# A change to a kernel

A Trainium2 kernel in Tile for eight cores. Each change is traced through the code before it is run; then its result is given, and at the end why.

## The inputs

From the reference program:

~~~python
kernel_name = 'mk_macaron_d1_jaxref_r4_876934'
~~~

The reference program's inputs, by name, type and shape, before any split over the cores:

~~~text
L0_attn_x: bfloat16 [2, 2048, 256]
L0_attn_W1_q: bfloat16 [512, 64]
L0_attn_W2_q: bfloat16 [512, 64]
L0_attn_W1_k: bfloat16 [256, 64]
L0_attn_W2_k: bfloat16 [256, 64]
L0_attn_W_v: bfloat16 [256, 256]
L0_attn_b_v: bfloat16 [256]
L0_attn_W_o: bfloat16 [256, 256]
L0_attn_b_o: bfloat16 [256]
L0_ffn_gate_w: bfloat16 [16, 256]
L0_ffn_gate_b: bfloat16 [16]
L0_ffn_We1: bfloat16 [16, 256, 128]
L0_ffn_be1: bfloat16 [16, 128]
L0_ffn_We2: bfloat16 [16, 128, 256]
L0_ffn_be2: bfloat16 [16, 256]
L0_ffn_We3: bfloat16 [16, 256, 128]
L0_ffn_be3: bfloat16 [16, 128]
L0_ffn_ws1: bfloat16 [256, 256]
L0_ffn_bs1: bfloat16 [256]
L0_ffn_ws2: bfloat16 [256, 256]
L0_ffn_bs2: bfloat16 [256]
L0_ffn_ws3: bfloat16 [256, 256]
L0_ffn_bs3: bfloat16 [256]
~~~

## The kernel

This version passes the check below. Parts that the changes do not touch are left out, as marked.

~~~python
import numpy as np
import ml_dtypes
import concourse.bass as bass
import concourse.tile as tile
# ... lines 5 to 10 stand in the diff
ET = mybir.EngineType
PAIRS = [(0, 1), (0, 2), (0, 3), (1, 2), (1, 3), (2, 3)]
JSIGN = [1, -1, 1, 1, -1, 1]
GROUPS8 = [list(range(8))]
C0, C1 = 272, 256
def input_shard_spec():
    return {"L0_attn_x": ("core_a", None, None)}
def head_of(g, cq):
    jp, ip = g // 2, g % 2
# ... lines 20 to 31 stand in the diff
            for i in range(4):
                for cc in range(6):
                    a, b = PAIRS[5 - cc if perm else cc]
                    roles = [(0, a), (1, b), (0, b), (1, a)]
                    if perm and JSIGN[cc] < 0:
# ... lines 37 to 48 stand in the diff
        f[:, i] = ((q >= 6 * i) & (q < 6 * i + 6)) * 6.0 ** -0.5
    f[:, 4:8] = 1.0
    f[:, 4] = 0.0
    f[:, 8] = q == 24
    f[:, 9] = 1e-5
    f[:, 10] = 0.5 * 17 * np.log(2.0)
    f[:, 11:15] = row[:, None] == 32 * np.arange(4)[None, :] + 16
    f[:, 16:144] = np.eye(128)
    return bf.astype(ml_dtypes.bfloat16), f
class K:
    def __init__(self, tc, ins, outs, ctx):
# ... lines 60 to 66 left out
        P = lambda name, bufs, **kw: ctx.enter_context(tc.tile_pool(name=name, bufs=bufs, **kw))
        self.cst = P("cst", 1)
        self.wk = P("wk", 2)
        self.exq = P("exq", 4)
        self.ps = P("ps", 2, space=bass.MemoryType.PSUM)
    def psA(self):
        return self.ps.tile([128, 2, 512], F32, name="A", tag="A", bufs=2)
    def psO(self):
        return self.ps.tile([128, 512], F32, name="O", tag="O", bufs=1)
    def psM(self, dt=F32):
        return self.ps.tile([128, 512 if dt == F32 else 1024], dt, name="M", tag="M", bufs=3)
    def load(self):
# ... lines 79 to 81 left out
        cb_d = nc.inline_tensor(bfn, name="cstb_dram")
        cf_d = nc.inline_tensor(fn, name="cstf_dram")
        self.xc = c.tile([128, 4, 256], BF, name="xc")
        self.xh = c.tile([128, 256], BF, name="xh")
        nc.vector.memset(self.xh[:], 0.0)
        x4 = x[0].rearrange("(T m r i) d -> T r m i d", m=4, r=4, i=32)
        ld = lambda eng, T: eng.dma_start(out=self.xc[:, T, :], in_=x4[T, bass.ds(r, 1)].rearrange("o m i d -> (o m) i d"))
        ld(nc.sync, 0)
        ld(nc.scalar, 1)
        nc.sync.dma_start(
            out=self.xh[1:16, :],
            in_=x[0, 127:127 + 15 * 128, :].rearrange("(m t) d -> m t d", t=128)[:, bass.ds(r * 32, 1), :].rearrange("m o d -> m (o d)"),
        )
        nc.scalar.dma_start(out=self.xh[0:1, :], in_=x[0][bass.ds((r * 32 + 127) % 128, 1), :])
# ... lines 96 to 112 stand in the diff
        nc.sync.dma_start(out=self.bst[0:16, :], in_=I["ffn_be1"][:, :])
# ... lines 114 to 120 stand in the diff
            for h in range(2):
                nc.gpsimd.dma_start(out=self.wnat[:, h, :, 64 * s:64 * s + 64],
                                    in_=I[f"attn_{nm}_q"][256 * h:256 * h + 256].rearrange("(p k) e -> p k e", k=2))
        self.wo = c.tile([128, 2, 256], BF, name="wo")
        nc.gpsimd.dma_start(out=self.wo[:], in_=I["attn_W_o"].rearrange("(k p) e -> p k e", k=2))
        self.ws1 = c.tile([128, 2, 256], BF, name="ws1")
        self.ws3 = c.tile([128, 2, 256], BF, name="ws3")
        self.ws2 = c.tile([128, 2, 256], BF, name="ws2")
        nc.sync.dma_start(out=self.ws1[:], in_=I["ffn_ws1"].rearrange("(p k) i -> p k i", k=2))
        nc.sync.dma_start(out=self.ws3[:], in_=I["ffn_ws3"].rearrange("(p k) i -> p k i", k=2))
        self.w1, self.w3, self.w2 = [], [], []
        for q in range(4):
            for nm, lst in (("1", self.w1), ("3", self.w3)):
                t = c.tile([128, 4, 2, 128], BF, name=f"w{nm}_{q}")
                nc.sync.dma_start(out=t[:], in_=I["ffn_We" + nm][4 * q:4 * q + 4].rearrange("e (p k) i -> p e k i", k=2))
                lst.append(t)
# ... lines 137 to 140 left out
            self.w2.append(t)
        self.be2a = c.tile([128, 256], BF, name="be2a")
        nc.vector.memset(self.be2a[:], 0.0)
        nc.sync.dma_start(out=self.be2a[0:16, :], in_=I["ffn_be2"][:, :])
        nc.sync.dma_start(out=self.be2a[16:17, :], in_=I["ffn_bs2"].rearrange("(o d) -> o d", o=1))
        self.wv = c.tile([128, 2, 256], BF, name="wv")
        nc.sync.dma_start(out=self.wv[:], in_=I["attn_W_v"].rearrange("(p k) e -> p k e", k=2))
        self.bv = c.tile([128, 2, 1], BF, name="bv")
        nc.sync.dma_start(out=self.bv[:], in_=I["attn_b_v"].rearrange("(k p o) -> p k o", k=2, o=1))
        self.bo = c.tile([128, 2], BF, name="bo")
        nc.sync.dma_start(out=self.bo[:], in_=I["attn_b_o"].rearrange("(p k) -> p k", k=2))
# ... lines 152 to 164 stand in the diff
            nc.gpsimd.memset(va[:], 0.0)
            nc.gpsimd.memset(va[:, :, :, 16:17], 1.0)
            self.va.append(va)
        nc.gpsimd.memset(self.cbt[1][:], 0.0)
        nc.gpsimd.memset(self.cbt[1][:, :, 16:17], 1.0)
    def prep_ffn(self):
        nc, c = self.nc, self.cst
        self.gT = c.tile([128, 2, 16], BF, name="gT")
        pt = self.psM(BF)
        for k in range(2):
            nc.tensor.transpose(pt[:, 16 * k:16 * k + 16], self.gnat[:, k::2], self.ident[0:16, 0:16])
        nc.vector.tensor_copy(self.gT[:].rearrange("p k e -> p (k e)"), pt[:, 0:32])
        pt = self.psM(BF)
        nc.tensor.transpose(pt[:, 0:36], self.bst[:, :], self.ident[0:36, 0:36])
        self.bias = c.tile([128, 36], F32, name="bias")
        nc.vector.tensor_copy(self.bias[:], pt[:, 0:36])
        self.mask = c.tile([128, 32], BF, name="mask")
        nc.vector.tensor_copy(self.mask[:], self.tri[:, bass.ds(self.r * 32, 32)])
        self.hm = c.tile([128, 1], F32, name="hm")
# ... lines 184 to 207 stand in the diff
                nc.tensor.matmul(pt[:, kc:kc + 1], lhsT=self.wo[:, hc, kc::2], rhs=self.bv[:, hc, :],
# ... lines 209 to 228 stand in the diff
        xt = c.tile([128, 5, 256], BF, name="l1x")
        for t in range(5):
            nc.vector.tensor_scalar(xt[:, t, :], src[t], rs[:, t:t + 1], nb[:, t:t + 1], ALU.mult, ALU.add)
        for dst, get in ((self.xn1, lambda t: xt[:, t, :]), (self.xT, lambda t: src[t])):
            for t in range(5):
                w = 16 if t == 0 else 128
                o = 0 if t == 0 else 128 * t - 112
                pt = self.psM(BF)
                for k in range(2):
# ... lines 238 to 268 stand in the diff
        if n % 128:
            starts = [0] + starts
        NT = len(starts)
        if bg:
            yield
        lg = self.psM()
        for ti, s in enumerate(starts):
            for k in range(2):
                nc.tensor.matmul(lg[:, 16 * ti:16 * ti + 16], lhsT=xn(k)[:, s:s + 128], rhs=self.gT[:, k, :],
                                 start=(ti == 0 and k == 0), stop=(k == 1), skip_group_check=True)
        T = lambda nm_, *sh: wk.tile([128, NT, *sh], F32, name=nm_, tag=f"{nm_}{NT}", bufs=1)
        V = nc.vector
        b16 = lambda ap: ap.unsqueeze(2).broadcast_to([128, NT, 16])
        lg3 = lg[:, 0:16 * NT].rearrange("p (t e) -> p t e", e=16)
        mx = T("g_mx")
        V.reduce_max(mx[:], lg3, axis=AX)
        ex = T("g_ex", 16)
        V.tensor_tensor(ex[:], lg3, b16(mx[:]), ALU.subtract)
        if bg:
            yield
            yield
        nc.scalar.activation(ex[:], ex[:], AF.Exp)
        sm = T("g_sm")
        V.reduce_sum(sm[:], ex[:], axis=AX)
        V.reciprocal(sm[:], sm[:])
        pr = T("g_pr", 16)
        V.tensor_tensor(pr[:], ex[:], b16(sm[:]), ALU.mult)
        sc = T("g_sc", 16)
        V.tensor_tensor(sc[:], pr[:], self.gb[:].unsqueeze(1).broadcast_to([128, NT, 16]), ALU.add)
# ... lines 298 to 300 left out
        V.tensor_tensor(m2, s2[:, :, :, 0], s2[:, :, :, 1], ALU.max)
        V.tensor_tensor(a2, s2[:, :, :, 0], s2[:, :, :, 1], ALU.add)
        t1 = T("g_t1", 4)[:].rearrange("p t g -> p (t g)")
        gs = T("g_gs", 4)[:].rearrange("p t g -> p (t g)")
        V.tensor_tensor(t1, m2[:, :, 0], m2[:, :, 1], ALU.add)
        V.tensor_tensor(gs, a2[:, :, 0], a2[:, :, 1], ALU.max)
        V.tensor_tensor(gs, gs, t1, ALU.max)
# ... lines 308 to 310 left out
        V.tensor_tensor(M[:], g2[:, :, :, 0], g2[:, :, :, 1], ALU.max)
        V.tensor_tensor(mm[:], g2[:, :, :, 0], g2[:, :, :, 1], ALU.min)
        th = T("g_th")
        th2 = T("g_th2")
        V.tensor_tensor(th[:], M[:, :, 0], M[:, :, 1], ALU.min)
        V.tensor_tensor(th2[:], mm[:, :, 0], mm[:, :, 1], ALU.max)
        V.tensor_tensor(th[:], th[:], th2[:], ALU.max)
        kp = T("g_kp", 4)
        V.tensor_tensor(kp[:], gs.rearrange("p (t g) -> p t g", g=4), th[:].unsqueeze(2).broadcast_to([128, NT, 4]), ALU.is_ge)
        V.tensor_scalar(kp[:], kp[:], -1.0, 1e30, ALU.add, ALU.mult)
        sc4 = sc[:].rearrange("p t (g f) -> p (t g) f", f=4)
        V.tensor_tensor(sc4, sc4, kp[:].rearrange("p t g -> p (t g)").unsqueeze(2).broadcast_to([128, NT * 4, 4]), ALU.add)
        t8 = T("g_t8", 8)
        for ti in range(NT):
            V.max(t8[:, ti, :], sc[:, ti, :])
        V.tensor_tensor(sc[:], sc[:], t8[:, :, 1:2].broadcast_to([128, NT, 16]), ALU.is_ge)
        V.tensor_tensor(cbt[:, 0:NT, 0:16], sc[:], pr[:], ALU.mult)
        if bg:
            for _ in range(4):
                yield
        cT = self.cst.tile([128, n], BF, name=f"cT{nm}")
        pt = self.psM(BF)
        for ti, s in enumerate(starts):
            nc.tensor.transpose(pt[:, 128 * ti:128 * ti + 128], cbt[:, ti, :], self.ident)
        h = n % 128
        if h:
            V.tensor_copy(cT[:, 0:h], pt[:, 0:h])
        V.tensor_copy(cT[:, h:n], pt[:, 128 * NT - (n - h):128 * NT])
        cdr = nc.dram_tensor(f"cdr{nm}", [16, n], BF)
        nc.sync.dma_start(out=cdr[:, :], in_=cT[0:16, :])
        parts = [(C0, 528)] if n == 528 else [(0, n)]
        self.cB = [None] if n == 528 else []
        for a, b in parts:
            cB = self.cst.tile([128, 16 * 272], BF, name=f"cB{nm}_{a}", tag="cB0" if nm == "g2" or (nm == "g1" and a == 0) else "cB1")
            cB = cB[:, 0:16 * (b - a)].rearrange("p (e t) -> p e t", e=16)
            nc.sync.dma_start(out=cB, in_=cdr[:, a:b].unsqueeze(0).broadcast_to([128, 16, b - a]))
            self.cB.append(cB)
        self.cT = cT
    def experts(self, e):
        if e < 16:
            q, f = e // 4, e % 4
            return (lambda k: self.w1[q][:, f, k, :], lambda k: self.w3[q][:, f, k, :], lambda k: self.w2[q][:, f, k::2],
                    self.bias[:, e:e + 1], self.bias[:, 16 + e:17 + e])
        s = e - 16
# ... lines 355 to 363 stand in the diff
        W2 = self.experts(e)[2]
        for k in range(2):
            self.nc.tensor.matmul(y[k], lhsT=W2(k), rhs=g, start=first and (k == 0 or not shared), stop=False, skip_group_check=True)
    def w2_end(self, y, cT):
        for k in range(2):
# ... lines 369 to 395 stand in the diff
                    nc.scalar.copy(cs, cp[:, 0:n])
                    nc.vector.tensor_tensor(w, w, cs, ALU.mult)
                else:
                    nc.vector.tensor_tensor(w, w, cB[:, e, :], ALU.mult)
            gs.append((e, w))
            if i >= LAG:
                self.w2_mm(y, shared, *gs[i - LAG][:1], gs[i - LAG][0] == 16, gs[i - LAG][1])
            yield
        for e, w in gs[18 - LAG:]:
            self.w2_mm(y, shared, e, e == 16, w)
        self.w2_end(y, cT)
        self.y = y
    def fb_h(self, xn, cB, wide):
# ... lines 409 to 414 left out
        for i, e in enumerate(self.ORDER):
            W1, W3, _, b1, b3 = self.experts(e)
            if wide:
                if i % 2 == 0:
                    t = self.psA()
                h = t[:, i % 2, :]
            else:
                h = self.psM()[:]
            for hi, W in ((0, W1), (1, W3)):
                for k in range(2):
                    nc.tensor.matmul(h[:, 256 * hi:256 * hi + n], lhsT=W(k), rhs=xn(k), start=(k == 0 and hi == 0),
                                     stop=(k == 1), skip_group_check=True)
            if wide:
                nc.scalar.activation(H1[:, i, :], h[:, 0:n], AF.Identity, bias=b1)
            else:
                nc.vector.tensor_scalar(H1[:, i, :], h[:, 0:n], b1, None, ALU.add)
            if e < 16:
                nc.vector.scalar_tensor_tensor(H3[:, i, :], h[:, 256:256 + n], b3, cB[:, e, :], ALU.add, ALU.mult)
            else:
                nc.vector.tensor_scalar(H3[:, i, :], h[:, 256:256 + n], b3, None, ALU.add)
            yield
    def fb_silu(self):
        nc = self.nc
        H1, H3 = self.H13
        self.tab(True)
        for a in range(0, 18, 9):
            nc.scalar.activation(H1[:, a:a + 9, :], H1[:, a:a + 9, :], AF.Silu)
        self.tab(False)
        for a in range(0, 18, 3):
# ... lines 444 to 450 stand in the diff
                yield
        self.w2_end(y, cT)
        self.y = y
    def resid(self, y, x, n, nm, bg=False):
        nc = self.nc
        x2 = self.cst.tile([128, 2, n], F32, name=nm)
# ... lines 457 to 468 stand in the diff
        for hi in range(2):
            p = self.psM()
            for half in range(2):
                a = 0
                for (Wt, xs) in srcs:
                    for k in range(2):
                        nc.tensor.matmul(p[:, 256 * half:256 * half + 256], lhsT=Wt[:, k, 2 * hi + half, :], rhs=xs(k),
# ... lines 476 to 520 stand in the diff
        if c == 0:
            self.halo = self.cst.tile([128, 2, 16], BF, name="halo")
            nc.vector.tensor_copy(self.halo[:], xn[:, :, 0:16])
# ... lines 524 to 536 stand in the diff
        kT = self.cst.tile([128, 8, 4, 32], BF, name=f"kT{c}")
        xa = self.cst.tile([128, 2, 8, 4, 32], BF, name=f"xa{c}", tag="xa")
        src = recv[:, bass.ds(self.b4, 4), :]
        nc.vector.tensor_scalar(kT[:], src[:, :, 0:256].rearrange("p r (m i) -> p m r i", i=32), self.e24, None, ALU.add)
        for k in range(2):
            nc.vector.tensor_copy(xa[:, k], src[:, :, 256 + 256 * k:512 + 256 * k].rearrange("p r (m i) -> p m r i", i=32))
        va = self.va[c]
        for mp in range(4):
            pv = self.psM()
            for mi in range(2):
                for k in range(2):
                    nc.tensor.matmul(pv[:, 256 * mi:256 * mi + 256], lhsT=xa[:, k, 2 * mp + mi].rearrange("p r i -> p (r i)"), rhs=self.wv[:, k, :],
                                     start=(k == 0 and mi == 0), stop=(k == 1), skip_group_check=True)
            nc.vector.tensor_copy(va[:, 2 * mp:2 * mp + 2, :, 0:16], pv[:].rearrange("p (m h d) -> p m h d", m=2, d=16))
        return kT
    def attn(self, c):
        nc, wk = self.nc, self.wk
        qp = self.qp[c]
# ... lines 555 to 558 left out
        steps = [(g, ms) for gp in range(2) for part in (packs[:d], packs[d:]) for g in (2 * gp, 2 * gp + 1) for ms in part]
        N = len(steps)
        Ss, Ps, Os = {}, {}, {}
        def widths(ms):
            o = 0
            for m in ms:
                q0 = max(0, 32 * (m - d))
                yield m, q0, 256 - q0, o
                o += 256 - q0
        def scores(i):
            g, ms = steps[i]
            jp, ip = g // 2, g % 2
            S = Ss[i] = self.psA()
            for m, q0, n, o in widths(ms):
                for jj in range(2):
                    j = 2 * jp + jj
                    nc.tensor.matmul(S[:, jj, 2 * o:2 * o + 2 * n].rearrange("p (a q) -> p a q", a=2),
                                     lhsT=self.kT[m // 8][32 * j:32 * j + 32, m % 8].rearrange("p r i -> p (r i)"),
                                     rhs=qp[32 * j:32 * j + 32, 2 * ip:2 * ip + 2, q0:256], start=True, stop=True)
        def expo(i):
            g, ms = steps[i]
            S = Ss.pop(i)
            w = 2 * sum(n for _, _, n, _ in widths(ms))
            P = Ps[i] = self.exq.tile([128, 2, 512], BF, name="P", tag="P")
            nc.scalar.activation(P[:, :, 0:w], S[:, :, 0:w], AF.Exp)
            for m, q0, n, o in widths(ms):
                if m >= d:
                    pv = P[:, :, 2 * o:2 * o + 2 * n].rearrange("p a (b q) -> p a b q", b=2)[:, :, :, 0:32]
                    nc.vector.tensor_tensor(pv, pv, self.mask[:].unsqueeze(1).unsqueeze(1).broadcast_to([128, 2, 2, 32]), ALU.min)
        def pv(i):
            g, ms = steps[i]
            P = Ps.pop(i)
            if ms is packs[0] and g % 2 == 0:
                Os[0] = self.psO()
            O = Os[0][:, 256 * (g % 2):256 * (g % 2) + 256]
            for m, q0, n, o in widths(ms):
                for cq in range(4):
                    nc.tensor.matmul(O[32 * cq:32 * cq + 32, q0:256], lhsT=self.va[m // 8][:, m % 8, head_of(g, cq), :],
                                     rhs=P[:, cq // 2, 2 * o + n * (cq % 2):2 * o + n * (cq % 2) + n],
                                     start=(m == 0 and g % 2 == 0), stop=(ms is packs[-1] and m == ms[-1]),
                                     tile_position=(0, 32 * cq), skip_group_check=True)
            if ms is packs[-1]:
                Ob = wk.tile([128, 256], F32, name="Ob", tag="Ob")
                nc.vector.tensor_copy(Ob[:], O)
                todo.append(lambda: den(g, Ob))
        def den(g, Ob):
            db = self.psM()
            for t in range(2):
                nc.tensor.matmul(db[:, 256 + 4 * t:260 + 4 * t], lhsT=Ob[:, 128 * t:128 * t + 128], rhs=self.dsel,
                                 start=(t == 0), stop=True, skip_group_check=True)
            rd = wk.tile([128, 8], F32, name="rd", tag="rd")
            nc.vector.reciprocal(rd[:], db[:, 256:264])
            rb = wk.tile([128, 256], F32, name="rb", tag="rb", bufs=1)
            nc.vector.tensor_copy(rb[:].rearrange("p (t d) -> p t d", d=32), rd[:].unsqueeze(2).broadcast_to([128, 8, 32]))
            todo.append(lambda: norm(g, Ob, db, rb))
        def norm(g, Ob, db, rb):
            for t in range(2):
                nc.tensor.matmul(db[:, 128 * t:128 * t + 128], lhsT=rb[:, 128 * t:128 * t + 128],
                                 rhs=self.identf, start=False, stop=True, skip_group_check=True)
            nc.vector.tensor_tensor(at[:, g, :], Ob[:], db[:, 0:256], ALU.mult)
# ... lines 619 to 621 left out
        for i in range(N):
# ... lines 623 to 629 left out
            yield
        pv(N - 1)
        while todo:
            todo.pop(0)()
    def out_proj(self, c, at, x2):
        nc = self.nc
        h = 16 if c == 0 else 0
        x3 = self.cst.tile([128, 2, 256], F32, name=f"x3_{c}")
        for k in range(2):
            po = self.psM()
            for g in range(4):
                nc.tensor.matmul(po[:, 0:256], lhsT=self.wop[:, g, k::2], rhs=at[:, g, :], start=(g == 0), stop=(g == 3))
            nc.vector.scalar_tensor_tensor(x3[:, k, :], po[:, 0:256], self.bot[:, k:k + 1], x2[:, k, h:h + 256], ALU.add, ALU.add)
        xb = self.wk.tile([128, 2 * 272], BF, name="r_b", tag="r_b")[:, 0:512].rearrange("p (k t) -> p k t", k=2)
        nc.vector.tensor_copy(xb, x3[:])
        return x3, xb
    def finish(self, c, y, x3):
        nc, tc = self.nc, self.tc
        x4 = self.wk.tile([128, 2, 256], BF, name="x4", tag="x4", bufs=1)
        for k in range(2):
            nc.vector.scalar_tensor_tensor(x4[:, k, :], y[k], 0.5, x3[:, k, :], ALU.mult, ALU.add)
        yield
        ob = self.cst.tile([128, 2, 128, 2], BF, name=f"ob{c}")
        pt = self.psM(BF)
        for t in range(2):
            for k in range(2):
                nc.tensor.transpose(pt[:, 256 * t + 128 * k:256 * t + 128 * k + 128], x4[:, k, 128 * t:128 * t + 128], self.ident)
        for t in range(2):
            nc.vector.tensor_copy(ob[:, t].rearrange("p d k -> p k d"), pt[:, 256 * t:256 * t + 256].rearrange("p (k d) -> p k d", k=2))
        ev = self.cst.tile([128, 6144], BF, name=f"ev{c}", tag="r0" if c else "r1")[:, 0:4096].rearrange("p (s f) -> p s f", s=8)
        obf = ob[:].rearrange("p t d k -> p (t d k)")
        with tc.collective(replica_groups=GROUPS8, shared_outs=[ev], sems=1) as cc:
            (s,) = cc.sems
            cc.remote_dma_broadcast_einops(ev, obf, remote_sem=s, repeat="R p f -> S p R f")
            cc.wait_inc(s, 16, acquire=[ev])
        o6 = self.out.rearrange("b (t m r i) d -> t b m i r d", t=4, m=4, r=4, i=32)
        for b in range(2):
            for t in range(2):
# ... lines 668 to 686 stand in the diff
        for _ in range(5):
            yield
        yield from self.fb_h(lambda k: xn[:, k, :], cB, False)
        yield
        yield
        self.fb_silu()
        yield
        yield
        yield
        yield from self.fb_w2(cT[:])
        yield
        yield from self.finish(0, self.y, x3)
    @staticmethod
    def drain(gen):
        for _ in gen:
            pass
    def run(self):
        nc, tc = self.nc, self.tc
        self.qp, self.kT, self.x2 = {}, {}, {}
        with tc.manual_schedule(engines={ET.Activation, ET.PE}):
            self.load()
            self.body()
# ... lines 709 to 742 stand in the diff
        self.drain(self.ffn_direct(lambda k: xn[:, k, :], 256, self.cT[:], self.cB[0], late=True))
        self.drain(self.finish(1, self.y, x3))
def kernel(tc, ins, outs):
    import contextlib
    with contextlib.ExitStack() as ctx:
        K(tc, ins, outs, ctx).run()
~~~

## The check

Each version is built for the chip and then run in the instruction-level simulator with its race detector on. The run must end, and the outputs must be finite and agree with the reference within bounds. A version can fail by a data race, a semaphore race, a deadlock, NaN or inf, wrong values, a read of memory that it has not written, or a refusal by the build. The simulator fills memory that was never written with NaN and refuses most reads of bytes that still belong to an earlier tile. Tile gives a tile its slot at its first write; tiles of one tag take their slots in the order in which the code first writes them, while other ready work may be reordered; a deadlock over slots is found when the kernel is built.

## Change 1, to the kernel above

~~~diff
--- before.py
+++ after.py
@@ -5,6 +5,7 @@
 from concourse import mybir
 BF = mybir.dt.bfloat16
 F32 = mybir.dt.float32
+I32 = mybir.dt.int32
 AF = mybir.ActivationFunctionType
 ALU = mybir.AluOpType
 AX = mybir.AxisListType.X
@@ -20,12 +21,13 @@
     jj, ii = cq // 2, cq % 2
     return 4 * (2 * jp + jj) + 2 * ip + ii
 def const_tables():
-    bf = np.zeros((128, 128 * 3 + 1024 + 256), np.float32)
+    bf = np.zeros((128, 400 + 1024 + 256), np.float32)
     bf[:, 0:128] = np.eye(128)
     row = np.arange(128)
     grp = np.where(row % 32 < 24, (row // 32) * 4 + (row % 32) // 6, -1 - row)
-    bf[:, 128:256] = (grp[:, None] == grp[None, :]) * (grp[:, None] >= 0)
-    bf[:, 256:384] = np.where(row[None, :] >= row[:, None], 3.0e38, 0.0)
+    bf[:, 128:144] = grp[:, None] == np.arange(16)[None, :]
+    bf[:, 144:272] = 1.0 / 256.0
+    bf[:, 272:400] = np.where(row[None, :] >= row[:, None], 3.0e38, 0.0)
     for wk, perm in ((0, False), (1, True)):
         sel = np.zeros((128, 4, 128), np.float32)
         for j in range(4):
@@ -37,12 +39,12 @@
                         roles = roles[2:] + roles[:2]
                     for ty, (s, f) in enumerate(roles):
                         sel[64 * s + 16 * j + 4 * i + f, ty, 32 * j + 6 * i + cc] = 1.0
-        bf[:, 384 + 512 * wk:896 + 512 * wk] = sel.reshape(128, 512)
+        bf[:, 400 + 512 * wk:912 + 512 * wk] = sel.reshape(128, 512)
     for ip in range(2):
         for cq in range(4):
             for d in range(16):
                 src = 16 * (4 * (cq // 2) + 2 * ip + cq % 2) + d
-                bf[src, 1408 + 128 * ip + 32 * cq + d] = 1.0
+                bf[src, 1424 + 128 * ip + 32 * cq + d] = 1.0
     f = np.zeros((128, 144), np.float32)
     q = row % 32
     for i in range(4):
@@ -96,17 +98,17 @@
         ld(nc.sync, 2)
         ld(nc.scalar, 3)
         self.tab(False)
-        cb = c.tile([128, 1664], BF, name="cstb")
+        cb = c.tile([128, 1680], BF, name="cstb")
         cf = c.tile([128, 144], F32, name="cstf")
-        nc.gpsimd.dma_start(out=cb[:, 0:384], in_=cb_d[:, 0:384])
+        nc.gpsimd.dma_start(out=cb[:, 0:400], in_=cb_d[:, 0:400])
         nc.gpsimd.dma_start(out=cf[:], in_=cf_d[:, :])
         self.gnat = c.tile([16, 256], BF, name="gnat")
         nc.scalar.dma_start(out=self.gnat[:], in_=I["ffn_gate_w"][:, :])
         self.gb = c.tile([128, 16], BF, name="gb")
         nc.scalar.dma_start(out=self.gb[:], in_=I["ffn_gate_b"].rearrange("(o e) -> o e", o=1).broadcast_to([128, 16]))
-        self.ident, self.G, self.tri = cb[:, 0:128], cb[:, 128:256], cb[:, 256:384]
-        self.selq, self.selk = cb[:, 384:896], cb[:, 896:1408]
-        self.selo = [cb[:, 1408:1536], cb[:, 1536:1664]]
+        self.ident, self.GH, self.ones, self.tri = cb[:, 0:128], cb[:, 128:144], cb[:, 144:272], cb[:, 272:400]
+        self.selq, self.selk = cb[:, 400:912], cb[:, 912:1424]
+        self.selo = [cb[:, 1424:1552], cb[:, 1552:1680]]
         self.im, self.hm4, self.e24 = cf[:, 0:4], cf[:, 4:8], cf[:, 8:9]
         self.eps, self.lnsc, self.dsel, self.identf = cf[:, 9:10], cf[:, 10:11], cf[:, 11:15], cf[:, 16:144]
         self.bst = c.tile([36, 128], BF, name="bst")
@@ -114,7 +116,7 @@
         nc.sync.dma_start(out=self.bst[16:32, :], in_=I["ffn_be3"][:, :])
         nc.gpsimd.dma_start(out=self.bst[32:34, :], in_=I["ffn_bs1"].rearrange("(s i) -> s i", s=2))
         nc.gpsimd.dma_start(out=self.bst[34:36, :], in_=I["ffn_bs3"].rearrange("(s i) -> s i", s=2))
-        nc.gpsimd.dma_start(out=cb[:, 384:1664], in_=cb_d[:, 384:1664])
+        nc.gpsimd.dma_start(out=cb[:, 400:1680], in_=cb_d[:, 400:1680])
         self.wnat = c.tile([128, 3, 2, 128], BF, name="wnat")
         for s, nm in ((0, "W1"), (1, "W2")):
             nc.gpsimd.dma_start(out=self.wnat[:, 2, :, 64 * s:64 * s + 64], in_=I[f"attn_{nm}_k"].rearrange("(p k) e -> p k e", k=2))
@@ -152,13 +154,13 @@
         self.cbt = [c.tile([128, 5, 128], BF, name=f"cbt{w}") for w in range(2)]
         self.warm = c.tile([128, 512], BF, name="warm")
         nc.vector.memset(self.warm[:], 0.0)
-        self.ones = c.tile([128, 128], BF, name="ones")
-        nc.vector.memset(self.ones[:], 1.0 / 256.0)
         nc.vector.memset(self.cbt[0][:], 0.0)
         nc.vector.memset(self.cbt[0][:, :, 16:17], 1.0)
-        for i in range(16):
-            wp = self.psA()
-            nc.tensor.matmul(wp[:, 0, 0:512], lhsT=self.ones[:], rhs=self.warm[:], start=True, stop=True)
+        self.rbk = [c.tile([128, 2, 128], F32, name=f"rbk{w}") for w in range(2)]
+        for w in range(2):
+            nc.vector.memset(self.rbk[w][:], 0.0)
+        for i in range(12):
+            self.dummy(self.psA()[:, 0, :])
         self.va = []
         for ch in range(2):
             va = c.tile([128, 8, 16, 32], BF, name=f"va{ch}")
@@ -184,24 +186,29 @@
         nc.vector.tensor_copy(self.hm[:], self.hm4[:, bass.ds(self.r, 1)])
     def prep_attn(self):
         nc, c = self.nc, self.cst
-        self.W = []
-        for w in range(3):
+        self.W = {}
+        for w in (2, 0, 1):
             Wt = c.tile([128, 2, 4, 128], BF, name=f"Wext{w}")
             pt = self.psM(BF)
             for k in range(2):
                 nc.tensor.transpose(pt[:, 128 * k:128 * k + 128], self.wnat[:, w, k, :], self.ident)
             nt = self.wk.tile([128, 256], BF, name="natT", tag="natT")
-            nc.scalar.copy(nt[:], pt[:, 0:256])
+            nc.vector.tensor_copy(nt[:], pt[:, 0:256])
+            yield
             for k in range(2):
                 pm = self.psM()
                 nc.tensor.matmul(pm[:], lhsT=nt[:, 128 * k:128 * k + 128], rhs=self.selk if w == 2 else self.selq, start=True, stop=True)
-                nc.scalar.copy(Wt[:, k].rearrange("p a b -> p (a b)"), pm[:])
-            self.W.append(Wt)
+                (nc.scalar.copy if k else nc.vector.tensor_copy)(Wt[:, k].rearrange("p a b -> p (a b)"), pm[:])
+                yield
+            self.W[w] = Wt
         self.wop = c.tile([128, 4, 256], BF, name="wop")
-        for g in range(4):
+        for gp in range(2):
             pm = self.psM()
-            nc.tensor.matmul(pm[:, 0:256], lhsT=self.selo[g % 2], rhs=self.wo[:, g // 2, :], start=True, stop=True)
-            nc.scalar.copy(self.wop[:, g, :], pm[:, 0:256])
+            for ip in range(2):
+                nc.tensor.matmul(pm[:, 256 * ip:256 * ip + 256], lhsT=self.selo[ip], rhs=self.wo[:, gp, :],
+                                 start=(ip == 0), stop=True, skip_group_check=True)
+            nc.scalar.copy(self.wop[:, 2 * gp:2 * gp + 2, :], pm[:].rearrange("p (a b) -> p a b", a=2))
+            yield
         pt = self.psM()
         for kc in range(2):
             for hc in range(2):
@@ -209,20 +216,34 @@
                                  start=(hc == 0), stop=(hc == 1))
         self.bot = c.tile([128, 2], F32, name="bot")
         nc.vector.tensor_tensor(self.bot[:], pt[:, 0:2], self.bo[:], ALU.add)
+    def dummy(self, dst):
+        self.nc.tensor.matmul(dst, lhsT=self.warm[:, 0:128], rhs=self.warm[:], start=True, stop=True, skip_group_check=True)
+    def rsqrt(self, x, w):
+        V = self.nc.vector
+        y = self.wk.tile([128, w], F32, name="rs_y", tag=f"rs_y{w}")
+        t = self.wk.tile([128, w], F32, name="rs_t", tag=f"rs_t{w}")
+        V.tensor_scalar(y[:].bitcast(I32), x[:].bitcast(I32), 1, None, ALU.logical_shift_right)
+        V.tensor_scalar(y[:].bitcast(I32), y[:].bitcast(I32), -1, 0x5F3759DF, ALU.mult, ALU.add)
+        for _ in range(2):
+            V.tensor_tensor(t[:], y[:], y[:], ALU.mult)
+            V.tensor_tensor(t[:], t[:], x[:], ALU.mult)
+            V.tensor_scalar(t[:], t[:], -0.5, 1.5, ALU.mult, ALU.add)
+            V.tensor_tensor(y[:], y[:], t[:], ALU.mult)
+        return y
     def tab(self, silu):
-        self.nc.scalar.preload_act_table_set("silu_and_others" if silu else "natural_log_exp_and_others")
+        self.nc.scalar.preload_act_table_set("silu_and_others" if silu else "exp_and_others")
     def ln1(self):
         nc, wk, c = self.nc, self.wk, self.cst
         st = c.tile([128, 5, 6], F32, name="l1st")
         mv = c.tile([128, 5, 2], F32, name="l1mv")
-        rs = c.tile([128, 5], F32, name="l1rs")
         nb = c.tile([128, 5], F32, name="l1nb")
         src = [self.xh[:]] + [self.xc[:, t, :] for t in range(4)]
         for t in range(5):
             nc.vector.bn_stats(st[:, t, :], src[t])
             nc.vector.bn_aggr(mv[:, t, :], st[:, t, :])
-        nc.scalar.activation(rs[:], mv[:, :, 1], AF.Ln, bias=self.eps)
-        nc.scalar.activation(rs[:], rs[:], AF.Exp, scale=-0.5)
+        xe = c.tile([128, 5], F32, name="l1xe")
+        nc.vector.tensor_scalar(xe[:], mv[:, :, 1], 1e-5, None, ALU.add)
+        rs = self.rsqrt(xe, 5)
         nc.vector.scalar_tensor_tensor(nb[:], mv[:, :, 0], -1.0, rs[:], ALU.mult, ALU.mult)
         self.xT = c.tile([128, 2, 528], BF, name="xT")
         self.xn1 = c.tile([128, 2, 528], BF, name="xn1")
@@ -238,31 +259,46 @@
                     nc.tensor.transpose(pt[:, w * k:w * k + w], get(t)[0:w, k::2], self.ident[0:w, 0:w])
                 eng = nc.vector.tensor_copy if dst is self.xn1 else nc.scalar.copy
                 eng(dst[:, :, o:o + w], pt[:, 0:2 * w].rearrange("p (k t) -> p k t", k=2))
-    def ln_T(self, xb, xsrc, n, name, bg=False):
+    def ln_T(self, xb, xsrc, n, name, act=False):
         nc = self.nc
         mean = self.psM()
         for k in range(2):
-            nc.tensor.matmul(mean[:, 0:n], lhsT=self.ones[:], rhs=xb[:, k, :], start=(k == 0), stop=(k == 1))
-        yield
+            nc.tensor.matmul(mean[:, 0:n], lhsT=self.ones, rhs=xb[:, k, :], start=(k == 0), stop=(k == 1))
         d = self.wk.tile([128, 2 * 272], F32, name="ln_d", tag="ln_d")[:, 0:2 * n].rearrange("p (k t) -> p k t", k=2)
         nc.vector.tensor_tensor(d, xsrc, mean[:, 0:n].unsqueeze(1).broadcast_to([128, 2, n]), ALU.subtract)
+        yield
         sq = self.wk.tile([128, 2 * 272], BF, name="ln_sq", tag="ln_sq")[:, 0:2 * n].rearrange("p (k t) -> p k t", k=2)
-        if bg:
+        if act:
+            nc.scalar.activation(sq, d, AF.Square)
+        else:
             nc.vector.tensor_tensor(sq, d, d, ALU.mult)
-            yield
-        else:
-            nc.scalar.activation(sq, d, AF.Square)
+        yield
+        h = n % 128
+        tl = ([(0, h)] if h else []) + [(s, 128) for s in range(h, n, 128)]
+        NT = len(tl)
         var = self.psM()
-        for k in range(2):
-            nc.tensor.matmul(var[:, 0:n], lhsT=self.ones[:], rhs=sq[:, k, :], start=(k == 0), stop=(k == 1))
-        for _ in range(3 if bg else 1):
-            yield
-        rs = self.wk.tile([128, 272], F32, name="ln_rs", tag="ln_rs")[:, 0:n]
-        nc.scalar.activation(rs, var[:, 0:n], AF.Ln, bias=self.eps)
-        nc.scalar.activation(rs, rs, AF.Exp, scale=-0.5)
+        for ti, (s, w) in enumerate(tl):
+            for k in range(2):
+                nc.tensor.matmul(var[0:w, ti:ti + 1], lhsT=sq[:, k, s:s + w], rhs=self.ones[:, 0:1],
+                                 start=(k == 0), stop=(k == 1), skip_group_check=True)
+        xe = self.wk.tile([128, NT], F32, name="ln_xe", tag=f"ln_xe{NT}")
+        if h:
+            nc.vector.memset(xe[:, 0:1], 1.0)
+            nc.vector.tensor_scalar(xe[0:h, 0:1], var[0:h, 0:1], 1e-5, None, ALU.add)
+        nc.vector.tensor_scalar(xe[:, NT - 2:NT], var[:, NT - 2:NT], 1e-5, None, ALU.add)
+        rs = self.rsqrt(xe, NT)
+        rb = self.wk.tile([128, NT, 128], F32, name="ln_rb", tag=f"ln_rb{NT}", bufs=1)
+        nc.gpsimd.tensor_copy(rb[:], rs[:].unsqueeze(2).broadcast_to([128, NT, 128]))
+        yield
+        yield
+        yield
+        rsb = self.psM()
+        for ti, (s, w) in enumerate(tl):
+            nc.tensor.matmul(rsb[:, s:s + w], lhsT=rb[0:w, ti, :], rhs=self.identf[0:w, 0:w], start=(ti == 0), stop=True, skip_group_check=True)
         xn = self.cst.tile([128, 2, n], BF, name=name)
-        nc.vector.tensor_tensor(xn[:], d, rs.unsqueeze(1).broadcast_to([128, 2, n]), ALU.mult)
+        nc.vector.tensor_tensor(xn[:], d, rsb[:, 0:n].unsqueeze(1).broadcast_to([128, 2, n]), ALU.mult)
         self.xn = xn
+        yield
     def gate(self, xn, n, cbt, nm, bg=False):
         nc, wk = self.nc, self.wk
         starts = list(range(n % 128, n, 128))
@@ -355,9 +391,9 @@
         return (lambda k: self.ws1[:, k, 128 * s:128 * s + 128], lambda k: self.ws3[:, k, 128 * s:128 * s + 128],
                 lambda k: self.ws2[:, s, k::2], self.bias[:, 32 + s:33 + s], self.bias[:, 34 + s:35 + s])
     ORDER = [16, 17] + list(range(16))
-    def y_tiles(self, n):
+    def y_tiles(self, n, y_in_O):
         if n <= 256:
-            t = self.psM()
+            t = self.psO() if y_in_O else self.psM()
             return [t[:, 0:n], t[:, 256:256 + n]], True
         return [self.psO()[:, 0:n], self.psM()[:, 0:n]], False
     def w2_mm(self, y, shared, e, first, g):
@@ -369,27 +405,32 @@
             self.nc.tensor.matmul(y[k], lhsT=self.be2a[:, k::2], rhs=cT, start=False, stop=True, skip_group_check=True)
     def ffn_direct(self, xn, n, cT, cB, late=False):
         nc, wk = self.nc, self.wk
-        y, shared = self.y_tiles(n)
+        y, shared = self.y_tiles(n, True)
+        tA = [self.psA(), self.psA()]
+        bank = lambda j: tA[(j % 4) // 2][:, j % 2, :]
         if late:
             WB = self.cst.tile([128, 6144], BF, name="f_wb", tag="r1")
         gs = []
         LAG = 10 if late else 3
         for i, e in enumerate(self.ORDER):
             W1, W3, _, b1, b3 = self.experts(e)
-            h = self.psA()
+            if n <= 256:
+                h = [bank(i)[:, 0:n], bank(i)[:, 256:256 + n]]
+            else:
+                h = [bank(2 * i)[:, 0:n], bank(2 * i + 1)[:, 0:n]]
             for hi, W in ((0, W1), (1, W3)):
                 for k in range(2):
-                    nc.tensor.matmul(h[:, hi, 0:n], lhsT=W(k), rhs=xn(k), start=(k == 0), stop=(k == 1))
+                    nc.tensor.matmul(h[hi], lhsT=W(k), rhs=xn(k), start=(k == 0 and (hi == 0 or n > 256)), stop=(k == 1), skip_group_check=True)
             if e < 16 and cB is None:
                 cp = self.psM()
                 nc.tensor.matmul(cp[:, 0:n], lhsT=self.ident[:, e:e + 1].broadcast_to([128, 128]), rhs=cT, start=True, stop=True)
             s1 = wk.tile([128, 272], BF, name="f_s", tag="f_s", bufs=3)[:, 0:n]
-            nc.scalar.activation(s1, h[:, 0, 0:n], AF.Silu, bias=b1)
+            nc.scalar.activation(s1, h[0], AF.Silu, bias=b1)
             if not late:
                 w = wk.tile([128, 272], BF, name="f_w", tag="f_w", bufs=6)[:, 0:n]
             else:
                 w = WB[:, 256 * i:256 * i + 256]
-            nc.vector.scalar_tensor_tensor(w, h[:, 1, 0:n], b3, s1, ALU.add, ALU.mult)
+            nc.vector.scalar_tensor_tensor(w, h[1], b3, s1, ALU.add, ALU.mult)
             if e < 16:
                 if cB is None:
                     cs = wk.tile([128, 272], BF, name="f_c", tag="f_c", bufs=3)[:, 0:n]
@@ -444,7 +485,7 @@
             (nc.gpsimd if a % 2 else nc.vector).tensor_tensor(H3[:, a:a + 3, :], H1[:, a:a + 3, :], H3[:, a:a + 3, :], ALU.mult)
     def fb_w2(self, cT):
         H3 = self.H13[1]
-        y, shared = self.y_tiles(256)
+        y, shared = self.y_tiles(256, False)
         for i, e in enumerate(self.ORDER):
             self.w2_mm(y, shared, e, e == 16, H3[:, i, :])
             if i % 3 == 2:
@@ -457,12 +498,9 @@
         xb = self.wk.tile([128, 2 * 272], BF, name="r_b", tag="r_b")[:, 0:2 * n].rearrange("p (k t) -> p k t", k=2)
         for k in range(2):
             nc.vector.scalar_tensor_tensor(x2[:, k, :], y[k], 0.5, x[:, k, :], ALU.mult, ALU.add)
-            if bg:
-                nc.gpsimd.tensor_copy(xb[:, k, :], x2[:, k, :])
-            else:
-                nc.scalar.copy(xb[:, k, :], x2[:, k, :])
+            nc.gpsimd.tensor_copy(xb[:, k, :], x2[:, k, :])
         return x2, xb
-    def ext_norm(self, srcs, out, bg=False):
+    def ext_norm(self, srcs, out, which, act=False):
         nc, wk = self.nc, self.wk
         nt = len(srcs) * 2
         pr = []
@@ -476,45 +514,53 @@
                                          start=(a == 0 and half == 0), stop=(a == nt - 1), skip_group_check=True)
                         a += 1
             a = wk.tile([128, 256], F32, name="e_a", tag="e_a", bufs=2)
-            if not bg:
-                yield
-            (nc.vector.tensor_copy if bg else nc.scalar.copy)(a[:], p[:, 0:256])
-            m = wk.tile([128, 256], F32, name="e_m", tag="e_m", bufs=4)
+            (nc.scalar.copy if act else nc.vector.tensor_copy)(a[:], p[:, 0:256])
+            m = wk.tile([128, 256], F32, name="e_m", tag="e_m", bufs=2)
             nc.vector.tensor_tensor(m[:], a[:], p[:, 256:512], ALU.mult)
             pr.append(m)
-        L = wk.tile([128, 256], F32, name="e_L", tag="e_L", bufs=2)
+            yield
+        L = wk.tile([128, 256], F32, name="e_L", tag="e_L", bufs=1)
         nc.vector.tensor_tensor(L[:], pr[0][:], pr[1][:], ALU.subtract)
         sq = wk.tile([128, 256], BF, name="e_sq", tag="e_sq", bufs=2)
-        if bg:
-            nc.vector.tensor_tensor(sq[:], L[:], L[:], ALU.mult)
+        if act:
+            nc.scalar.activation(sq[:], L[:], AF.Square)
         else:
-            yield
-            nc.scalar.activation(sq[:], L[:], AF.Square)
+            nc.gpsimd.tensor_tensor(sq[:], L[:], L[:], ALU.mult)
+        yield
         yield
         n2 = self.psM()
-        nc.tensor.matmul(n2[:, 0:256], lhsT=self.G, rhs=sq[:], start=True, stop=True)
-        rn = wk.tile([128, 256], F32, name="e_rn", tag="e_rn", bufs=2)
-        nc.vector.tensor_scalar(rn[:], n2[:, 0:256], 1e-24, 2.0 ** 17, ALU.max, ALU.mult)
-        for _ in range(5 if bg else 1):
-            yield
-        nc.scalar.activation(rn[:], rn[:], AF.Ln)
-        nc.scalar.activation(rn[:], rn[:], AF.Exp, scale=-0.5, bias=self.lnsc)
-        nc.vector.tensor_tensor(out, L[:], rn[:], ALU.mult)
-    def qkv_send(self, c, xn, bg=False):
+        for t in range(2):
+            nc.tensor.matmul(n2[:, 16 * t:16 * t + 16], lhsT=sq[:, 128 * t:128 * t + 128], rhs=self.GH,
+                             start=(t == 0), stop=True, skip_group_check=True)
+        xe = wk.tile([128, 32], F32, name="e_xe", tag="e_xe")
+        nc.vector.tensor_scalar(xe[:], n2[:, 0:32], 1e-24, None, ALU.max)
+        rn = self.rsqrt(xe, 32)
+        rb = self.rbk[which]
+        nc.gpsimd.tensor_copy(rb[:].rearrange("p t (j q) -> p (t j) q", q=32)[:, :, 0:24].rearrange("p a (i c) -> p a i c", c=6),
+                              rn[:].rearrange("p (a i) -> p a i", i=4).unsqueeze(3).broadcast_to([128, 8, 4, 6]))
+        yield
+        yield
+        yield
+        rsb = self.psM()
+        for t in range(2):
+            nc.tensor.matmul(rsb[:, 128 * t:128 * t + 128], lhsT=rb[:, t, :], rhs=self.identf, start=(t == 0), stop=True, skip_group_check=True)
+        nc.vector.tensor_tensor(out, L[:], rsb[:, 0:256], ALU.mult)
+        yield
+    def qkv_send(self, c, xn, act):
         nc, tc, wk = self.nc, self.tc, self.wk
         h = 16 if c == 0 else 0
         pay = self.cst.tile([128, 768], BF, name=f"pay{c}")
         xo = xn[:, :, h:h + 256]
         nc.gpsimd.tensor_copy(pay[:, 256:768].rearrange("p (k t) -> p k t", k=2), xo)
         xs = lambda k: xn[:, k, h:h + 256]
-        yield from self.ext_norm([(self.W[2], xs)], pay[:, 0:256], bg)
+        yield from self.ext_norm([(self.W[2], xs)], pay[:, 0:256], 0, act)
         recv = self.cst.tile([128, 6144], BF, name=f"recv{c}", tag=f"r{c}")[:].rearrange("p (s f) -> p s f", s=8)
         with tc.collective(replica_groups=GROUPS8, shared_outs=[recv], sems=1) as cc:
             (s,) = cc.sems
             cc.remote_dma_broadcast_einops(recv, pay[:], remote_sem=s, repeat="R p f -> S p R f")
             cc.wait_inc(s, 16, acquire=[recv])
         self.recv = recv
-    def q_ext(self, c, xn, bg=False):
+    def q_ext(self, c, xn, act):
         nc, wk = self.nc, self.wk
         h = 16 if c == 0 else 0
         xs = lambda k: xn[:, k, h:h + 256]
@@ -524,13 +570,13 @@
             nc.vector.tensor_scalar(self.halo[:, :, 0:1], self.halo[:, :, 0:1], self.hm[:], None, ALU.mult)
         xp = wk.tile([128, 2, 8, 32], BF, name="xp", tag="xp")
         for k in range(2):
-            nc.vector.tensor_copy(xp[:, k, :, 1:32], xs(k).rearrange("p (m i) -> p m i", i=32)[:, :, 0:31])
-        nc.vector.tensor_copy(xp[:, :, :, 0], self.halo[:, :, 8 * c:8 * c + 8])
+            nc.gpsimd.tensor_copy(xp[:, k, :, 1:32], xs(k).rearrange("p (m i) -> p m i", i=32)[:, :, 0:31])
+        nc.gpsimd.tensor_copy(xp[:, :, :, 0], self.halo[:, :, 8 * c:8 * c + 8])
         lq = wk.tile([128, 256], F32, name="lq", tag="lq")
-        yield from self.ext_norm([(self.W[0], xs), (self.W[1], lambda k: xp[:, k].rearrange("p m i -> p (m i)"))], lq[:], bg)
+        yield from self.ext_norm([(self.W[0], xs), (self.W[1], lambda k: xp[:, k].rearrange("p m i -> p (m i)"))], lq[:], 1, act)
         qp = self.cst.tile([128, 4, 256], BF, name=f"qp{c}")
         for i in range(4):
-            (nc.gpsimd if bg else nc.vector).tensor_scalar(qp[:, i, :], lq[:], self.im[:, i:i + 1], None, ALU.mult)
+            nc.gpsimd.tensor_scalar(qp[:, i, :], lq[:], self.im[:, i:i + 1], None, ALU.mult)
         self.qp[c] = qp
     def kv_recv(self, c, recv):
         nc = self.nc
@@ -668,19 +714,23 @@
                 for m in range(4):
                     eng = nc.sync if (c == 0 or m % 2 == 0) else nc.scalar
                     eng.dma_start(out=o6[2 * c + t, b, m], in_=ev[32 * m:32 * m + 32, 4 * b:4 * b + 4, 256 * t:256 * t + 256])
-    def chain(self, c, xb, x2, n, recv):
-        yield from self.ln_T(xb, x2[:], n, f"xn2_{c}")
+    def chain(self, c, recv, act):
+        a, b = ((0, C0), (C0, 528))[c]
+        x2, xb = self.resid(self.y, self.xT[:, :, a:b], b - a, f"x2_{c}")
+        self.x2[c] = x2
+        yield
+        yield
+        yield from self.ln_T(xb, x2[:], b - a, f"xn2_{c}", act)
         xn = self.xn
-        yield from self.qkv_send(c, xn)
+        yield from self.qkv_send(c, xn, act)
         recv[c] = self.recv
-        yield from self.q_ext(c, xn)
+        yield from self.q_ext(c, xn, act)
     def bg_second(self):
         yield
         x3, xb = self.out_proj(0, self.at0, self.x2[0])
         yield
-        yield from self.ln_T(xb, x3[:], 256, "xn3_0", bg=True)
+        yield from self.ln_T(xb, x3[:], 256, "xn3_0")
         xn = self.xn
-        yield
         yield from self.gate(lambda k: xn[:, k, :], 256, self.cbt[1], "g2", bg=True)
         cT, cB = self.cT, self.cB[0]
         yield
@@ -709,34 +759,37 @@
     def body(self):
         self.prep_ffn()
         self.ln1()
-        self.prep_attn()
         self.drain(self.gate(lambda k: self.xn1[:, k, :], 528, self.cbt[0], "g1"))
         cT1, cB1 = self.cT, self.cB
         recv = {}
         self.tab(True)
-        ch = []
-        for c, (a, b) in enumerate(((0, C0), (C0, 528))):
-            xn = lambda k, a=a, b=b: self.xn1[:, k, a:b]
-            for i, _ in enumerate(self.ffn_direct(xn, b - a, cT1[:, a:b], cB1[c])):
-                if c == 1 and i in (4, 7):
-                    next(ch[0])
-            self.x2[c], xb = self.resid(self.y, self.xT[:, :, a:b], b - a, f"x2_{c}", bg=c == 0)
-            ch.append(self.chain(c, xb, self.x2[c], b - a, recv))
+        prep = self.prep_attn()
+        for i, _ in enumerate(self.ffn_direct(lambda k: self.xn1[:, k, 0:C0], C0, cT1[:, 0:C0], None)):
+            if i >= 2:
+                next(prep, None)
+        self.drain(prep)
+        ch0 = self.chain(0, recv, True)
+        next(ch0)
+        for i, _ in enumerate(self.ffn_direct(lambda k: self.xn1[:, k, C0:528], 256, cT1[:, C0:528], cB1[1])):
+            next(ch0, None)
+        self.drain(ch0)
         self.tab(False)
-        while ch:
-            ch = [g for g in ch if next(g, 0) is None]
+        ch1 = self.chain(1, recv, False)
+        next(ch1)
         self.kT[0] = self.kv_recv(0, recv[0])
-        for i, _ in enumerate(self.attn(0)):
-            if i == 5:
-                self.kT[1] = self.kv_recv(1, recv[1])
+        for _ in self.attn(0):
+            next(ch1, None)
+        self.drain(ch1)
         self.at0 = self.at
         bg = self.bg_second()
-        for _ in self.attn(1):
+        for i, _ in enumerate(self.attn(1)):
+            if i == 6:
+                self.kT[1] = self.kv_recv(1, recv[1])
             next(bg, None)
         at1 = self.at
         self.drain(bg)
         x3, xb = self.out_proj(1, at1, self.x2[1])
-        self.drain(self.ln_T(xb, x3[:], 256, "xn3_1"))
+        self.drain(self.ln_T(xb, x3[:], 256, "xn3_1", True))
         xn = self.xn
         self.drain(self.gate(lambda k: xn[:, k, :], 256, self.cbt[0], "g3"))
         self.tab(True)
~~~

### Trace

1. Hunks in order.
   - `I32` is added. The constant table grows to 1680 columns: `GH` 128:144, `ones` 144:272, `tri` 272:400, sel 400:1424, selo 1424:1680. The `cb` tile, its two DMAs and its views move with it.
   - The `ones` tile is dropped, `rbk` (two zeroed [128,2,128] fp32) is added, and the warm-up goes through `dummy`.
   - `prep_attn` becomes a generator with a dict `W`; `wop` packs two results per bank.
   - `rsqrt` (integer seed, two Newton steps) replaces Ln/Exp in `ln1`, `ln_T` and `ext_norm`; the table set becomes `exp_and_others`.
   - `ln_T` and `ext_norm` reduce to per-token columns and spread the result back by an fp32 matmul.
   - `y_tiles` may use O; `ffn_direct` holds two A tiles.
   - `resid` and `q_ext` move work to GpSimd, `chain` and `body` are reordered; `kv_recv(1)` moves into `attn(1)`.

2. Do the table columns agree? sel is written at `400 + 512 * wk:912 + 512 * wk`, so 400:912 and 912:1424, as `selq` and `selk` read. selo goes to `1424 + 128 * ip + 32 * cq + d`, at most 1424+128+96+15 = 1663, inside 1680. `cb[:, 0:400]` carries ident, GH, ones and tri; the second DMA carries 400:1680. Every view has a writer before its reader. 1/256 is exact in bf16.

3. `rsqrt`: is the integer seed sound on an fp32 ALU? The shift is a raw-bit op, exact per the Trainium skill's page on DVE scalar operands. The next line computes `-1` times y plus 0x5F3759DF in fp32, about 1e9, so rounding costs some 64 to 128 units of a 2^23 mantissa, about 1e-5 of the seed. The seed itself is off by 3.4 percent; two Newton steps bring it to about 5e-6. For x = 1e-24, y is near 1e12 and y*y near 1e24: no overflow. The values are accurate enough beside bf16 outputs.

4. `ln_T`, n = 272. h = 16, `tl` = (0,16), (16,128), (144,128), NT = 3. `var[0:16, 0:1]`, then `var[:, 1:2]` and `var[:, 2:3]`, each a closed pair of matmuls. Does the start of ti=1 destroy ti=0? It clears bits, not data, and ti=0 is already complete, per the PSUM page. `xe[:, 0:1]` is set to 1.0, then rows 0:16 are overwritten; `xe[:, 1:3]` comes from `var[:, 1:3]`. No unwritten PSUM row is read. For n = 256, NT = 2 and `NT - 2` is 0: both columns are covered.

5. The spread: `rsb[:, s:s + w]` with lhsT `rb[0:w, ti, :]` and rhs `identf[0:w, 0:w]` gives out[m, j] = rb[j, m] = rs of token s+j. ti=0 starts with M = 128, clearing all four quadrants; ti=1 and 2 write disjoint columns 16:144 and 144:272 whose bits are clear, so they overwrite. Both operands are fp32. The final multiply has one PSUM input, which is legal.

6. `ext_norm`: `grp` is 4j+i for rows with q < 24 and negative otherwise, so `GH` has 16 usable columns. n2 columns are 16t + 4j + i. `rb` viewed as (t j) q has 8 blocks; 24 entries split i=4, c=6, matching `rn` viewed (a i) with a = 4t + j. Entries 24:32 stay at the memset zero, so there is no NaN there. The old factors 2^17 and `lnsc` cancelled, so plain n2^-0.5 is the same value. Padding rows of L are zero because sel is zero there; the output is zero as before, and `e24` is added after.

7. Does GpSimd meet PSUM anywhere? `xb` copies `x2`, `sq` multiplies `L`, `rb` copies `rn` (in `ln_T`, `rs`), `xp` copies xn and halo, `qp` multiplies `lq`, `pay` copies xn, `fb_silu` multiplies H1 and H3, and the memsets fill `va` and `cbt[1]`: all SBUF. Copies from PSUM in `prep_attn` and `ext_norm` are on ScalarE or VectorE. Closed.

8. `wop`: g = 2gp + ip, selo[ip], wo[gp], which equals the old `selo[g % 2]`, `wo[g // 2]`. ip=0 starts, ip=1 overwrites columns 256:512. The copy maps a to g. Right.

9. `ffn_direct` banks. n = 272: i=0 uses bank 0,1 of tA[0]; i=1 j=2,3, tA[1]; i=17 j=34,35, so 2,3, tA[1]. Each half starts its own bank. n = 256: i=0 bank 0, i=3 bank 3, i=17 bank 1; both halves share one bank and only hi=0,k=0 starts, so hi=1,k=0 finds clear bits and overwrites. Reuse after four trips (two for 272) waits on ACT and DVE readers of the same tile, which Tile orders by bank.

10. Could slots lock? Banks: A 4, O 1, M 3. In ffn0, y takes O and one M (first written at i=3 by `w2_mm`); `cp` and the prep tiles rotate in the other two, each read within its own step, so each is free before the next write that needs it in program order. `next(ch0)` emits `resid`, which frees O and M before ffn1's y writes O. ffn1 leaves all M to ch0. `next(ch1)` emits `resid` before `attn(0)` writes O. ffn1's first A write follows ffn0's last reader. In `attn`, `db` lives from `den` to `norm`, while `ln_T` and `ext_norm` tiles close in their step. No release lies behind a later need in the printed order.

11. Generators: prep has 11 yields; ffn0 has 18 trips, 16 from i=2 on, then a drain. `self.y` is read at the first `next` of each chain, before the next ffn sets it. `self.xn` is taken when `ln_T` ends, with no other `ln_T` alive. `self.qp[0]` exists after draining ch0, `qp[1]` after draining ch1, before `attn(1)`. Halo is written by ch0 and read by ch1.

12. Is `kT[1]` in time? It is set at `i == 6`. In `steps` the first part, `packs[:d]`, runs for two g before any later pack; a full m has n = 256 and fills 2n = 512 columns of S, so those packs hold one m each. With d = 8 (its line is left out) that is 16 steps of m < 8. A lookahead of one or two steps stays clear of it. `recv1` in slot r1 is read there, long before `finish(0)` writes ev under r1: the end of `ln_T`, the gate, five yields and 18 of `fb_h` come between. H13's tags stand in left-out lines, but `fb_h` too comes after i = 6.

13. Pools: `e_m` with bufs=2 holds just the pair, freed by L; `e_L` with bufs=1 is freed by the final multiply before the next call. `ln_rb` and `rbk` add about 4.5 KiB, while e_rn, ln_rs, half of e_m and one e_L leave, roughly 7 KiB. Space does not grow.

14. Tables: is Square or Copy used under silu? Ch0 does both during ffn1. The ScalarE page says cheap functions are filler in every set, though its list does not name Square outright. Ln has no printed user left. A small doubt remains.

15. Weighing: no fault was met. The riskiest new access is the partly written `var`, closed by `nc.vector.memset(xe[:, 0:1], 1.0)` with the 0:h read. Remaining doubt lies in builder rules for integer `tensor_scalar` and in the slot order of M. The forecast is that it will pass.

Verdict before the run: it passes the check (chance of passing: 79 in 100).

### Result

The version passed the check.

## Why change 1 passed

A near version read memory that it had not written, or went out of bounds:

~~~text
concourse.bass_interp.WorkerFailure: Worker process crashed during simulation: 1 (exit code 1), 2 (exit code 1), 3 (exit code 1), 4 (exit code 1), 5 (exit code 1), 6 (exit code 1), 7 (exit code 1), 8 (exit code 1)
Worker 1 raised RuntimeError: Attempt to read data for psum tensor M_771 (id: 63) accessed memory that's potentially conflicting with
- M_700 (line 79, id: 58)
(The other workers' er
~~~

From that version to this one:

~~~diff
--- before.py
+++ after.py
@@ -281,5 +281,5 @@
             for k in range(2):
                 nc.tensor.matmul(var[0:w, ti:ti + 1], lhsT=sq[:, k, s:s + w], rhs=self.ones[:, 0:1],
-                                 start=(ti == 0 and k == 0), stop=(k == 1), skip_group_check=True)
+                                 start=(k == 0), stop=(k == 1), skip_group_check=True)
         xe = self.wk.tile([128, NT], F32, name="ln_xe", tag=f"ln_xe{NT}")
         if h:
~~~

The weakest place is `var` in `ln_T` when n = 272. There `tl` is (0,16), (16,128), (144,128), so the ti=0 matmul writes 16 partitions and the next two write 128.

The deciding rule is on the Trainium skill's PSUM page: a starting matmul clears the written-bits of its bank only in the 32-partition quadrants it writes. A matmul without start then adds wherever a bit is still set.

The near version had `start=(ti == 0 and k == 0)`. Its only start covered quadrant 0. At ti=1 and ti=2 the matmuls met quadrants 1 to 3 with whatever bits an earlier tile of tag M had left, so they would add to that tile's bytes. The message fits this: a read for `M_771` conflicts with `M_700`. That `M_771` is `var` is likely, since the message does not name it but only that start line differs.

Here `start=(k == 0)` makes each ti clear the quadrants it is about to write, so its k=0 overwrites and its k=1 adds. The bits it clears under earlier columns do no harm: those pairs are complete and data is kept. Column 0 is read only as `var[0:h, 0:1]`, so its partitions from 16 on are never consumed.

`rsb` keeps `start=(ti == 0)` safely, because lhsT `rb[0:w, ti, :]` has 128 columns and the first start covers all four quadrants. On a chip neither version was run.

The trace in hindsight. The forecast was right. Step 4 came nearest: it showed that each later start leaves finished columns intact, but not why those starts are needed.

Step 5 stated the quadrant fact for `rsb`, "clearing all four quadrants", and it was not carried back to `var`, whose first start clears one.

Step 15 is incomplete: it closes the partly written `var` by `nc.vector.memset(xe[:, 0:1], 1.0)` "with the 0:h read" and leaves out the starts. That memset fills unwritten rows of `xe`. What protects `var` is `start=(k == 0)` together with the read of `var[0:h, 0:1]`.

The recounted sums hold: 1663, 11 yields, 4.5 KiB against about 7 KiB. Step 12 rested on the left-out `packs` and a supposed d = 8. The pass settles the doubts about integer `tensor_scalar` and M slots.

To carry over. When several matmuls of different output heights share a PSUM bank, check that every quadrant a later one writes has been cleared by a start covering it; a start on a 16-partition output clears only its own quadrant.
